# A change to a kernel

A Trainium2 kernel in raw Bass. Each change is traced through the code before it is run; then its result is given, and at the end why.

## The inputs

From the reference program:

~~~python
kernel_name = 'mk_seq_preln_d2_jaxref_r4_8c3e23'
~~~

The reference program's inputs, by name, type and shape:

~~~text
L0_attn_x: float32 [2, 2048, 256]
L0_attn_Wq: float32 [256, 256]
L0_attn_bq: float32 [256]
L0_attn_Wk: float32 [256, 64]
L0_attn_bk: float32 [64]
L0_attn_Wv: float32 [256, 64]
L0_attn_bv: float32 [64]
L0_attn_Wo: float32 [256, 256]
L0_attn_bo: float32 [256]
L0_attn_g1: float32 [256]
L0_attn_b1: float32 [256]
L0_attn_Wf1: float32 [256, 1024]
L0_attn_bf1: float32 [1024]
L0_attn_Wf2: float32 [1024, 256]
L0_attn_bf2: float32 [256]
L0_attn_g2: float32 [256]
L0_attn_b2: float32 [256]
L0_ffn_wqkv: float32 [2, 256, 1536]
L0_ffn_q_scale: float32 [2, 64]
L0_ffn_k_scale: float32 [2, 64]
L0_ffn_wo: float32 [2, 512, 256]
L0_ffn_ln_g: float32 [2, 256]
L0_ffn_ln_b: float32 [2, 256]
L0_ffn_w1: float32 [2, 256, 1364]
L0_ffn_b1: float32 [2, 1364]
L0_ffn_w2: float32 [2, 682, 256]
L0_ffn_b2: float32 [2, 256]
L1_attn_ln_w: float32 [256]
L1_attn_ln_b: float32 [256]
L1_attn_uv_w: float32 [1152, 256]
L1_attn_uv_b: float32 [1152]
L1_attn_gamma: float32 [2, 128]
L1_attn_beta: float32 [2, 128]
L1_attn_w: float32 [255]
L1_attn_o_w: float32 [256, 512]
L1_attn_o_b: float32 [256]
L1_ffn_weight: float32 [256, 256]
L1_ffn_alpha: float32 [1]
L1_ffn_bias: float32 [256]
~~~

## The kernel

This version passes the check below. Parts that the changes do not touch are left out, as marked.

~~~python
import math
from collections import Counter
from contextlib import ExitStack
import numpy as np
import concourse.bass as bass
from concourse import mybir
F32 = mybir.dt.float32
F32R = mybir.dt.float32r
ALU = mybir.AluOpType
ACT = mybir.ActivationFunctionType
AX = mybir.AxisListType
P = 128
D = 256
KC = D // P
# ... lines 15 to 19 left out
A_HEADS, A_KV, A_HD, A_WIN = 16, 4, 16, 64
A_GROUP = A_HEADS // A_KV
A_QK = (A_HEADS + A_KV) * A_HD
# ... lines 23 to 33 left out
def turns(order, steps):
    shifts = [shift for _, _, shift in order]
# ... lines 36 to 42 left out
class Ring:
# ... lines 44 to 48 left out
    def out(self, t, job, cols):
        return self.psum[:, self.banks[self.place[t, job][0]], 0:cols]
# ... lines 51 to 68 left out
    def written(self, t, ins, job):
        ins.then_inc(self.full[self.place[t, job][0]], 1)
    def read(self, t, ins, job):
        ins.then_inc(self.drained[self.place[t, job][0]], 1)
class Slots:
# ... lines 74 to 83 left out
    def out(self, use, cols):
        return self.psum[:, self.place[use][0], 0:cols]
# ... lines 86 to 95 left out
    def written(self, ins, use):
        ins.then_inc(self.full[self.place[use][0]], 1)
    def read(self, ins, use):
        ins.then_inc(self.drained[self.place[use][0]], 1)
# ... lines 100 to 115 left out
def layer_a(nc, io, psum, sem, raw):
# ... lines 117 to 143 left out
    with ExitStack() as ctx:
        def sb(n, shape, dt=F32):
            return ctx.enter_context(nc.sbuf_tensor("a1_" + n, shape, dt))
        ident = sb("ident", [P, P])
# ... lines 148 to 150 left out
        gb = sb("gb", [P, 2, KC])
# ... lines 152 to 174 left out
        x_in = [sb(f"x_in{b}", [P, D]) for b in both]
# ... lines 176 to 220 left out
        jobs.update(turn_f=["f"], up=["u"], down=["y"], setup_a=["sa"], setup_f=["sf"])
        ring = Ring(sem, psum, "a1_ring", range(8), [(t, (job, b)) for name, t, b in turns(order["pe"], NT)
                                                     if name in jobs and (t == 0 or not name.startswith("setup"))
                                                     for job in jobs[name]])
# ... lines 225 to 246 left out
        def _(sp):
            sp.dma_start(gb[:, 0, :], io["a_g1"]).then_inc(gb_in, 16)
            sp.dma_start(gb[:, 1, :], io["a_b1"]).then_inc(gb_in, 16)
            sp.dma_start(ident[:], io["ident"]).then_inc(gb_in, 16)
            def load(t, b):
                if t > 0:
                    sp.wait_ge(xn_ready[b], t)
                sp.dma_start(x_in[b][:], io["x0"][b, t * P:(t + 1) * P, :]).then_inc(x_loaded[b], 16)
            def consts(t, _):
# ... lines 256 to 265 left out
                for k in both:
                    for to in ("Y", "Y1"):
                        sp.dma_start(io[to][k, P - 1:P, :], zero[:]).then_inc(zeroed, 16)
            def load_r(t, _):
# ... lines 270 to 274 left out
                for n, of, at in (("w", "b1_wqkv", 9), ("w1", "b2_w1", 10), ("wo", "b1_wo", 11), ("w2", "b2_w2", 12), ("gb", "b2_gb", 13),
                                  ("b1", "b2_b1", 13)):
                    if t == at:
                        sp.dma_start(raw[n][:], io[of][0]).then_inc(raw_in, 16)
# ... lines 279 to 304 left out
        def _(pool):
# ... lines 306 to 318 left out
            def fill(n):
# ... lines 320 to 322 left out
                out, of = ((line[:, 0:at], w_rev[:, 0:1].broadcast_to([P, at])), (line[:, at:at + C_W], w_rev[:]),
                           (line[:, at + C_W:rest], w_rev[:]),
                           (line[:, rest:], w_rev[:, C_W - 1:C_W].broadcast_to([P, C_LINE - rest])))[n]
                pool.tensor_copy(out, of).then_inc(line_filled, 1)
# ... lines 327 to 331 left out
            def with_bias(t, b):
# ... lines 333 to 336 left out
                pool.tensor_tensor(xh_bo[b][:], xh[b][:], bo[:], ALU.add).then_inc(xb_ready[b], 1)
            def rope_(t, b):
                pool.wait_ge(turned[b], t + 1)
                pool.tensor_tensor(q_cos[b][:], q_cos[b][:], q_sin[b][:], ALU.add).then_inc(rope_ready[b], 1)
# ... lines 341 to 344 left out
            def parts_(t, b):
                pool.wait_ge(rope_ready[b], t + 1)
                ring.wait_last_full(pool, t, ("kT", b))
                rows = q_cos[b][:, A_HEADS * A_HD:].rearrange("p (h d) -> p h d", d=A_HD)
                pool.tensor_copy(parts[b][:, A_HEADS:, 0:2, :].bitcast(F32R),
                                 rows[:, :, None, :].broadcast_to([P, A_KV, 2, A_HD])).then_inc(hi_ready[b], 1)
# ... lines 351 to 353 left out
            def norm_f(t, _):
# ... lines 355 to 361 left out
                pool.tensor_tensor(res[:], res_in[:], b2[:, None, :].broadcast_to([P, BATCH, D]), ALU.add).then_inc(r_own, 1)
                pool.wait_ge(r_own, t + 1)
                pool.tensor_tensor(res[:], res[:], x1[:], ALU.add).then_inc(res_ready, 1)
# ... lines 365 to 370 left out
        def _(act):
# ... lines 372 to 375 left out
            for c in range(KC):
                act.activation(shift_rows[:, c, :], ones[:], ACT.Copy, scale=gb[:, 1, c:c + 1]).then_inc(rows_ready, 1)
            act.wait_ge(wqkv_in, 32)
            for c in range(KC):
                act.activation(w_hi[:, c, :], wqkv[:, c, :], ACT.Copy, scale=gb[:, 0, c:c + 1]).then_inc(w_hi_ready, 1)
# ... lines 381 to 399 left out
            def parts_(t, b):
                act.wait_ge(rope_ready[b], t + 1)
                ring.wait_last_full(act, t, ("qb", b))
                rows = q_cos[b][:, 0:A_HEADS * A_HD].rearrange("p (h d) -> p h d", d=A_HD)
                act.activation(parts[b][:, 0:A_HEADS, 0:4:2, :].bitcast(F32R),
                               rows[:, :, None, :].broadcast_to([P, A_HEADS, 2, A_HD]), ACT.Copy).then_inc(hi_ready[b], 1)
# ... lines 406 to 415 left out
            def exps(t, b, ms):
                for n, m in enumerate(ms):
                    act.wait_ge(top_ready[ms[0]][b], 2 * t + n + 1)
                    for j in range(4):
                        h = 4 * m + j
                        ins = act.activation(probs[b][:, h, :], probs[b][:, h, :], ACT.Exp,
                                             bias=neg_top[b][:, h:h + 1], scale=float(A_HD) ** -0.5)
# ... lines 423 to 461 left out
        def _(dve):
# ... lines 463 to 514 left out
            def rope_(t, b):
# ... lines 516 to 518 left out
                rows = ring.out(t, ("qkv", b), A_QK)
# ... lines 520 to 530 left out
            def parts_(t, b):
                dve.wait_ge(hi_ready[b], 2 * t + 2)
                rows = q_cos[b][:].rearrange("p (h d) -> p h d", d=A_HD)
# ... lines 534 to 572 left out
            def out(t, b):
                ring.wait_full(dve, t, ("wo", b))
                dve.wait_ge(xb_ready[b], t + 1)
                dve.wait_ge(xn_f_ready, t)
                dve.wait_ge(res_ready, t)
                ring.read(t, dve.tensor_tensor(x1[:, b, :], ring.out(t, ("wo", b), D), xh_bo[b][:], ALU.add), ("wo", b))
            def moments_f(t, _):
# ... lines 580 to 587 left out
                dve.tensor_scalar(var_f[:], mv_f[:, :, 1], EPS, None, ALU.add).then_inc(var_f_ready, 1)
# ... lines 589 to 610 left out
            def moments_y(t, _):
# ... lines 612 to 619 left out
                dve.tensor_scalar(var_y[:], mv_y[:, :, 1], EPS, None, ALU.add).then_inc(var_y_ready, 1)
# ... lines 621 to 632 left out
        def _(pe):
# ... lines 634 to 712 left out
            def values(t, b):
                pe.wait_ge(v_moved[b], 16 * t)
                pe.wait_ge(v_shifted[b], 16 * t + 16)
                for n in range(2):
# ... lines 717 to 720 left out
                    for h in range(8 * n, 8 * n + 8):
                        for half, v in ((0, v_back[b]), (1, v_now[b])):
                            rows = slice(A_WIN * half, A_WIN * half + A_WIN)
# ... lines 724 to 734 left out
            def out(t, b):
                if ring.apart(t, ("oT", b), ("wo", b)):
                    ring.wait_drained(pe, t, ("oT", b))
                ring.wait_bank(pe, t, ("wo", b))
                for c in range(KC):
                    ins = pe.matmul(ring.out(t, ("wo", b), D), oT[b][:, c, :], wo[:, c, :], start=(c == 0), stop=(c == KC - 1))
                ring.written(t, ins, ("wo", b))
# ... lines 742 to 776 left out
def layer_b(nc, io, psum, sem, raw, early):
# ... lines 778 to 819 left out
    with ExitStack() as ctx:
        def sb(n, shape, dt=F32):
            return ctx.enter_context(nc.sbuf_tensor(f"{name}_sb_{n}", shape, dt))
# ... lines 823 to 826 left out
        def over(n, at, shape):
            return nc.alloc_sbuf_tensor_at(f"{name}_{n}", shape, F32, offset=at)
        ident, ident_place = early["ident"], sb("ident", [P, P])
# ... lines 830 to 846 left out
        w_raw0, wo_raw0, w1_raw0, w2_raw0, gb, b1_raw = (raw[n] for n in ("w", "wo", "w1", "w2", "gb", "b1"))
# ... lines 848 to 893 left out
        jobs.update(turn_f=["f"], up=["w"], down=["y"], bias=["bias"])
        ring = Ring(sem, psum, f"{name}_ring", range(8), [(t, (job, b)) for stage, t, b in turns(order["pe"], steps)
                                                          if stage in jobs and (stage != "bias" or t == 0)
                                                          for job in jobs[stage]])
# ... lines 898 to 916 left out
        def tile_rows(a, t, b, cols=slice(0, D), back=0):
            at = (t % NT + 1) * P - back
            return a[b, at:at + P, cols]
        with ExitStack() as prepare:
# ... lines 921 to 930 left out
            def _(sp):
                for b in both:
                    sp.dma_start(h_in[b][:, 0:P], tile_rows(io["Y"], 0, b, slice(0, P))).then_inc(h_loaded[b], 16)
                    sp.dma_start(h_in[b][:, P:D], tile_rows(io["Y"], 0, b, slice(P, D), 1)).then_inc(h_loaded[b], 16)
# ... lines 935 to 943 left out
            def _(act):
# ... lines 945 to 947 left out
                for c in range(KC):
                    act.activation(w1_hi[:, c, :], w1_raw0[:, c, :], ACT.Copy, scale=gb[:, 0, c:c + 1]).then_inc(raw_hi, 1)
# ... lines 950 to 952 left out
            def _(dve):
# ... lines 954 to 968 left out
                dve.tensor_tensor(b1[:, 0, :], psum[:, 0, 0:n_in], b1_raw[:], ALU.add).then_inc(bias_done, 1)
# ... lines 970 to 978 left out
        def next_part(n):
            if n < 3:
                col = (1, 0, 2)[n]
# ... lines 982 to 985 left out
        def _(sp):
# ... lines 987 to 996 left out
            def residual(t, b):
                ring.wait_last_drained(sp, t, ("wo", b))
                if t >= NT:
                    sp.wait_ge(y2_stored[b], 16 * (t - NT + 1))
                sp.dma_start(res[b][:], tile_rows(io["Y"], t, b)).then_inc(res_loaded[b], 16)
            def load_f(t, b):
# ... lines 1003 to 1013 left out
                sp.dma_start(x_f[:, b, 0:P], tile_rows(io["Y1"], t, b, slice(0, P))).then_inc(f_loaded[b], 16)
                sp.dma_start(x_f[:, b, P:D], tile_rows(io["Y1"], t, b, slice(P, D), 1)).then_inc(f_loaded[b], 16)
# ... lines 1016 to 1028 left out
            def out(t, b):
                ring.wait_drained(sp, t, ("wo", b))
                sp.dma_start(tile_rows(io["Y1"], t, b), y1[b][:]).then_inc(stored[b], 16)
# ... lines 1032 to 1034 left out
            def swap(t, n):
                if t == NT:
                    raw, job = next_part(n)[0], (("k", 1), ("q", 1), ("v", 1), ("wo", 0), ("y", 1))[n]
                    col = (1, 0, 2)[n] if n < 3 else 0
# ... lines 1039 to 1043 left out
            def swap_f(t, m):
                if t == NT:
                    cols = slice(2 * m * P, (2 * m + 2) * P)
                    ring.wait_full(sp, t - 1, ("w", m))
                    sp.dma_start(w1_next[:, :, cols], io["b2_w1"][1][:, :, cols]).then_inc(next_f_in[m], 16)
# ... lines 1049 to 1057 left out
        def _(pool):
            pool.wait_ge(consts_ready, 9)
            def rope_(t, _):
                pool.wait_ge(rope_loaded, 16 * t + 16)
                for b in both:
                    for of in turned:
                        pool.wait_ge(of[b], t)
# ... lines 1065 to 1073 left out
            def project_k(t, b):
# ... lines 1075 to 1080 left out
                pool.tensor_tensor(k, k, qk_sin[b][:, 1, :, :], ALU.add).then_inc(sum_qk[b], 1)
# ... lines 1082 to 1084 left out
            def project_q(t, b):
                pool.wait_ge(turned[0][b], t + 1)
                q = qk_cos[b][:, 0, :, :]
                pool.tensor_tensor(q, q, qk_sin[b][:, 0, :, :], ALU.add).then_inc(qk_ready[b], 1)
# ... lines 1089 to 1107 left out
        def _(act):
            act.wait_ge(consts_ready, 9)
            def load(t, b):
# ... lines 1111 to 1115 left out
                act.dma_start(h_in[b][:, 0:P], tile_rows(io["Y"], t, b, slice(0, P))).then_inc(h_loaded[b], 16)
                act.dma_start(h_in[b][:, P:D], tile_rows(io["Y"], t, b, slice(P, D), 1)).then_inc(h_loaded[b], 16)
# ... lines 1118 to 1191 left out
            def swap_f(t, m):
                if t == NT:
                    act.wait_ge(next_f_in[m], 16)
                    cols = slice(2 * m * P, (2 * m + 2) * P)
# ... lines 1196 to 1202 left out
        def _(dve):
# ... lines 1204 to 1281 left out
            def out(t, b):
                ring.wait_full(dve, t, ("wo", b))
                dve.wait_ge(res_loaded[b], 16 * t + 16)
                dve.wait_ge(stored[b], 16 * t)
                ring.read(t, dve.tensor_tensor(y1[b][:], ring.out(t, ("wo", b), D), res[b][:], ALU.add), ("wo", b))
            def moments(t, _):
# ... lines 1288 to 1294 left out
                dve.tensor_scalar(var[:], mv[:, :, 1], EPS, None, ALU.add).then_inc(var_ready, 1)
# ... lines 1296 to 1323 left out
            def bias(t, _):
                if t == 0:
                    ring.wait_full(dve, t, ("bias", 0))
                    ring.read(t, dve.tensor_tensor(b1[:, 1, :], ring.out(t, ("bias", 0), n_in), b1[:, 1, :], ALU.add), ("bias", 0))
                    ring.wait_drained(dve, t, ("bias", 0))
                    dve.sem_inc(early_done, 1)
            def swap_f(t, m):
                if t == NT:
                    cols = slice(2 * m * P, (2 * m + 2) * P)
# ... lines 1333 to 1343 left out
        def _(pe):
            pe.wait_ge(consts_ready, 9)
            def bias(t, _):
                if t == 0:
                    pe.wait_ge(early_in, 16)
                    ring.wait_bank(pe, t, ("bias", 0))
# ... lines 1350 to 1433 left out
            def turn_o(t, b):
# ... lines 1435 to 1438 left out
                for c in range(pairs):
                    ins = pe.transpose(ring.out(t, ("oT", b), 512)[:, c * P:(c + 1) * P], o_n[b][:, c * P:(c + 1) * P], ident[:])
                ring.written(t, ins, ("oT", b))
            def out(t, b):
                if ring.apart(t, ("oT", b), ("wo", b)):
                    ring.wait_drained(pe, t, ("oT", b))
                if t == NT:
                    pe.wait_ge(next_lo, 4)
                ring.wait_bank(pe, t, ("wo", b))
                for c in range(pairs):
                    ins = product3(pe, ring.out(t, ("wo", b), D), oT_hi[b][:, c, :], oT_lo[b][:, c, :], wo_hi[:, c, :],
                                   wo_lo[:, c, :], c == 0, c == pairs - 1)
                ring.written(t, ins, ("wo", b))
            def turn_f(t, _):
                pe.wait_ge(xn_ready, t + 1)
                ring.wait_bank(pe, t, ("f", 0))
                for c in range(KC):
                    for b in both:
                        ins = pe.transpose(ring.out(t, ("f", 0), 512)[:, c * 256 + b * P:c * 256 + (b + 1) * P],
                                           xn[:, b, c * P:(c + 1) * P], ident[:])
                ring.written(t, ins, ("f", 0))
            def up(t, m):
# ... lines 1461 to 1469 left out
                ring.written(t, ins, ("w", m))
            def down(t, b):
# ... lines 1472 to 1474 left out
                tok = slice(b * P, (b + 1) * P)
# ... lines 1476 to 1480 left out
                ring.written(t, ins, ("y", b))
            in_turns(order["pe"], steps, {"bias": bias, "turn_h": turn_h, "project_k": project_k, "project_q": project_q,
                                      "project_v": project_v, "turn_qk": turn_qk, "scores": scores, "scores2": scores2,
                                      "turn_p": turn_p, "turn_p2": turn_p2, "values": values, "turn_o": turn_o, "out": out,
                                      "turn_f": turn_f, "up": up, "down": down})
# ... lines 1486 to 1492 stand in the diff
C_CHUNKS = SEQ // C_CHUNK
C_TILES = BATCH * C_CHUNKS * NT
C_EARLY = {"ident": (P,), "w_raw": (KC, C_PROJ), "b_v_raw": (C_E,), "d_w": (KC, D), "rows": (2 * D,), "x_in": (2, D), "y_in": (2, D), "gb": (2, KC)}
C_LINE = 2 * SEQ
C_SPAN = (SEQ - P) + (SEQ - C_CHUNK) + C_CHUNK
def layer_c(nc, io, psum, sem, early):
    LAG, AHEAD, RING = 3, 3, 3
    last_chunk = LAG + (C_CHUNKS - 1) * NT // 2
    first_slot, last_slot = -4, LAG + C_TILES // 2
    narrow, outputs = (0, 1, 2, 7), (3, 4, 5, 6)
    def step_in(slot):
        for b, begin in enumerate((0, last_chunk)):
            if 0 <= slot - begin < C_STEPS:
                return [C_STEPS * b + slot - begin]
        return []
# ... lines 1508 to 1510 left out
    def pe_order():
        for slot in range(first_slot, last_slot):
            for n in range(2):
# ... lines 1514 to 1516 left out
                if n == 1:
                    for step in step_in(slot + 1):
                        yield "turn_h", step
                        if step == 0:
                            yield "shifts", 0
# ... lines 1522 to 1526 left out
                if n == 0:
                    for step in step_in(slot):
                        yield "base", step
                        yield "u", (step, 0)
                        yield "u", (step, 1)
            for step in step_in(slot):
# ... lines 1533 to 1538 left out
    def bank_uses():
        slot_banks = tuple(range(8))
        for stage, at in pe_order():
            if stage == "scores":
                slot_banks = narrow
            if stage == "values":
                if at % NT == 0:
                    for e in range(C_EC):
                        yield ("o", (at // NT, e)), outputs
            elif stage == "shifts":
                yield ("shifts", 0), slot_banks
                yield ("shifts", 1), slot_banks
            else:
                yield (stage, at), slot_banks
    with ExitStack() as ctx:
        def sb(n, shape, dt=F32):
            return ctx.enter_context(nc.sbuf_tensor(f"c1_{n}", shape, dt))
        def over(n, at, shape, dt=F32):
            return nc.alloc_sbuf_tensor_at(f"c1_{n}", shape, dt, offset=at)
        def here():
            return -(-nc.sbuf_base // 32) * 32
        ident, ident_place = early["ident"], sb("ident", [P, P])
        late_at, late = here(), sb("late", [P, 8 * D + 8 * D])
        early_place = sb("early", [P, 4 * D + 8])
        v_lo_at, v_lo = here(), sb("v_lo", [P, NT, C_E], F32R)
        kern_at, kern_lo = here(), [sb(f"kern_lo{n}", [P, C_CHUNK], F32R) for n in range(RING)]
        v_hi = sb("v_hi", [P, NT, C_E], F32R)
        qk_hi, qk_lo = sb("qk_hi", [P, 2, SEQ], F32R), sb("qk_lo", [P, 2, SEQ], F32R)
        w_hi, w_lo = sb("w_hi", [P, KC, C_PROJ], F32R), sb("w_lo", [P, KC, C_PROJ], F32R)
# ... lines 1568 to 1574 stand in the diff
        x2 = [sb(f"x2{k}", [P, 2, D]) for k in range(2)]
        xn = sb("xn", [P, 2, D])
        r_out = [sb(f"r_out{k}", [P, 2, D]) for k in range(2)]
        rope = sb("rope", [P, 2, C_STEP])
        stats, mv, var, rstd = sb("stats", [P, 2, 6]), sb("mv", [P, 2, 2]), sb("var", [P, 2, 2]), sb("rstd", [P, 2, 2])
        hT_hi = [sb(f"hT_hi{k}", [P, KC, C_STEP], F32R) for k in range(2)]
        hT_lo = [sb(f"hT_lo{k}", [P, KC, C_STEP], F32R) for k in range(2)]
        base = sb("base", [P, 2, C_STEP])
        turned = sb("turned", [P, 2, 2, C_STEP])
        u_out = sb("u_out", [P, C_EC, C_STEP])
        y_stats, y_mv, y_var, y_rstd = sb("y_stats", [P, 4, 6]), sb("y_mv", [P, 4, 2]), sb("y_var", [P, 4]), sb("y_rstd", [P, 4])
        kern_hi = [sb(f"kern_hi{n}", [P, C_CHUNK], F32R) for n in range(RING)]
        v_act = over("v_act", v_lo_at, [P, NT, C_E])
        kern = [over(f"kern{n}", kern_at + 4 * n * C_CHUNK, [P, C_CHUNK]) for n in range(RING)]
        u_in, yT_hi = over("u_in", late_at, [P, C_EC, C_CHUNK]), over("yT_hi", late_at, [P, KC, C_CHUNK], F32R)
        yT_lo = over("yT_lo", late_at + 4096, [P, KC, C_CHUNK], F32R)
        x3, x_out = over("x3", late_at + 8192, [P, 4, D]), over("x_out", late_at + 12288, [P, 4, D])
        b_v_raw = over("b_v_raw", late_at + 10240, [P, C_E])
# ... lines 1593 to 1599 stand in the diff
             "consts_ready", "x_loaded", "summed", "var_ready", "rstd_ready", "xn_ready", "h_hi_ready", "rope_in", "rotated",
             "turned_ready", "q_hi_ready", "q_lo_ready", "v_lo_ready", "r_ready", "u_stored", "scaled", "pool_own"))
        r_stored = [sem(f"c1_r_stored{k}") for k in range(2)]
        (row_in, later_in, rows_ready, w_hi_ready, w_ready, b_ready, bias_in, dve_setup) = (
            sem(f"c1_{n}") for n in ("row_in", "later_in", "rows_ready", "w_hi_ready", "w_ready", "b_ready",
# ... lines 1605 to 1610 left out
        def step_rows(a, n, pad=0):
            at = pad + n % C_STEPS * C_STEP
            return a[n // C_STEPS][at:at + C_STEP, :].rearrange("(w p) d -> p w d", p=P)
# ... lines 1614 to 1619 left out
        def step_cols(n):
            return slice(n % C_STEPS * C_STEP, (n % C_STEPS + 1) * C_STEP)
        @block.sync
        def _(sp):
            def load(n):
                if n > 0:
                    sp.wait_ge(summed, n)
                    sp.dma_start(x_in[:], step_rows(io["X"], n)).then_inc(x_loaded, 16)
                    sp.dma_start(y_in[:], step_rows(io["Y"], n, P)).then_inc(x_loaded, 16)
                if n == 0:
                    sp.dma_start(rope[:], io["c_rope"][:, 0, :, :]).then_inc(rope_in, 16)
                    for dst, src in ((b_raw[:], io["c_b_col"]), (b_v_raw[:], io["c_b_v"].partition_broadcast(P)),
                                     (gamma[:], io["c_gamma"]), (beta[:], io["c_beta"]),
                                     (o_b[:], io["c_o_b"].partition_broadcast(P))):
                        sp.dma_start(dst, src).then_inc(row_in, 16)
                if n == 2:
                    toeplitz = bass.AP(tensor=io["LINE"].tensor, offset=P - 1, ap=[[C_LINE - 1, P], [1, C_SPAN]])
                    sp.dma_start(bias[:, 0:C_SPAN], toeplitz).then_inc(bias_in, 16)
            def u(n):
                ring.wait_drained(sp, ("u", (n, 0)))
                ring.wait_drained(sp, ("u", (n, 1)))
                sp.dma_start(io["U"][n // C_STEPS][:, :, step_cols(n)], u_out[:]).then_inc(u_stored, 16)
            def next_rope(n):
                if n + 1 < BATCH * C_STEPS:
                    sp.wait_ge(rotated, n + 1)
                    sp.dma_start(rope[:], io["c_rope"][:, (n + 1) % C_STEPS, :, :]).then_inc(rope_in, 16)
            def residual(n):
                sp.wait_ge(r_ready, n + 1)
                sp.dma_start(step_rows(io["R"], n), r_out[n % 2][:]).then_inc(r_stored[n % 2], 16)
            def steps_of(g):
                return C_STEPS * (g // C_CHUNKS) + C_CHUNK // C_STEP * (g % C_CHUNKS + 1)
# ... lines 1651 to 1662 left out
                    ring.wait_full(sp, ("turn_y", (g - 1, 1)))
                sp.dma_start(x3[:], chunk_rows(io["R"], g)).then_inc(r_in_done, 16)
            def store(g):
                for n in range(2):
# ... lines 1667 to 1679 stand in the diff
                        if i % NT == 11:
                            load_r(i // NT)
                        if i % NT == 12:
                            load_u(i // NT)
# ... lines 1684 to 1690 left out
        def _(pool):
# ... lines 1692 to 1698 left out
            def sum_(n):
# ... lines 1700 to 1704 left out
                pool.tensor_tensor(x2[n % 2][:], x_in[:], y_in[:], ALU.add).then_inc(summed, 1)
# ... lines 1706 to 1708 left out
            def residual(n):
                pool.wait_ge(xn_ready, n + 1)
                if n == 0:
                    pool.wait_ge(row_in, 80)
                r = r_out[n % 2]
                pool.tensor_tensor(r[:], x2[n % 2][:], r[:], ALU.add).then_inc(pool_own, 1)
                pool.wait_ge(pool_own, n + 1)
                pool.tensor_tensor(r[:], r[:], o_b[:, None, :].broadcast_to([P, 2, D]), ALU.add).then_inc(r_ready, 1)
            def base_(n):
                pool.wait_ge(rotated, n + 1)
                pool.tensor_tensor(turned[:, :, 0, :], turned[:, :, 0, :], turned[:, :, 1, :], ALU.add).then_inc(turned_ready, 1)
# ... lines 1720 to 1723 left out
            def add_bias(g):
# ... lines 1725 to 1727 left out
                pool.tensor_tensor(x_out[:], x3[:], d_bias[:, None, :].broadcast_to([P, 4, D]), ALU.add).then_inc(biased, 1)
# ... lines 1729 to 1738 left out
            for slot in range(first_slot, last_slot):
                tile(tile_in(slot, 0) + AHEAD - 1)
                for n in step_in(slot):
                    base_(n)
                for n in step_in(slot + 2):
                    moments(n)
                for n in step_in(slot + 1):
                    residual(n)
                for n in step_in(slot + 3):
# ... lines 1748 to 1752 left out
        def _(act):
            for dst, src in ((d_w[:], io["d_w"]), (alpha[:], io["d_alpha"].partition_broadcast(P)),
# ... lines 1755 to 1757 left out
            for c in range(KC):
                act.activation(shift_rows[:, c, :], ones[:], ACT.Copy, scale=gb[:, 1, c:c + 1]).then_inc(rows_ready, 1)
            for c in range(KC):
                act.activation(w_hi[:, c, :], w_raw[:, c, :], ACT.Copy, scale=gb[:, 0, c:c + 1]).then_inc(w_hi_ready, 1)
# ... lines 1762 to 1765 left out
                act.activation(hT_hi[n % 2][:], ring.out(("turn_h", n), 512).rearrange("p (c q) -> p c q", c=KC), ACT.Copy)\
                   .then_inc(h_hi_ready, 1)
            def base_(n):
                if n == 0:
# ... lines 1770 to 1778 stand in the diff
                    act.wait_ge(q_lo_ready, n)
                for k in range(2):
                    for a in range(2):
                        ins = act.activation(turned[:, k, a, :], base[:, a, :], ACT.Identity, bias=beta[:, k, a:a + 1],
                                             scale=gamma[:, k, a:a + 1])
                ins.then_inc(scaled, 1)
            def u(n, m):
                if n > 0 and m == 0:
                    act.wait_ge(u_stored, 16 * n)
                ring.wait_full(act, ("u", (n, m)))
                for k in (2 * m, 2 * m + 1):
                    ins = act.activation(u_out[:, k, :], ring.out(("u", (n, m)), 512)[:, (k % 2) * C_STEP:(k % 2 + 1) * C_STEP],
                                         ACT.Silu, bias=b_col[:, k:k + 1])
                ring.read(ins, ("u", (n, m)))
            def v(n, w):
# ... lines 1794 to 1796 left out
                act.activation(v_act[:, 2 * (n % C_STEPS) + w, :], ring.out(("v", (n, w)), C_E), ACT.Silu)
                ring.read(act.activation(v_hi[:, 2 * (n % C_STEPS) + w, :], ring.out(("v", (n, w)), C_E), ACT.Silu), ("v", (n, w)))
# ... lines 1799 to 1815 left out
            for slot in range(first_slot, last_slot):
                for n in step_in(slot - 1):
                    v(n, 1)
                tile(tile_in(slot, 0) + AHEAD - 1)
                for n in step_in(slot):
# ... lines 1821 to 1824 left out
                for n in step_in(slot + 1):
                    turn_h(n)
                for n in step_in(slot):
# ... lines 1828 to 1832 left out
        def _(dve):
            own = Links(dve, dve_own)
            dve.wait_ge(consts_ready, 5)
            def moments(n):
# ... lines 1837 to 1843 left out
                dve.tensor_scalar(var[:, :, 0], mv[:, :, 1], EPS, None, ALU.add)
                dve.tensor_scalar(var[:, :, 1], mv[:, :, 1], 1.0 + EPS, EPS * EPS, ALU.mult, ALU.add).then_inc(var_ready, 1)
# ... lines 1846 to 1853 left out
                        ins = dve.tensor_scalar(out[:, w, :], x2[n % 2][:, w, :], mv[:, w, 0:1], rstd[:, w, k:k + 1],
                                                ALU.subtract, ALU.mult)
                ins.then_inc(xn_ready, 1)
            def weights():
                for c in range(KC):
# ... lines 1859 to 1868 stand in the diff
                dve.sem_inc(b_ready, 2)
                dve.tensor_copy(b_rows[:], b_v_raw[:]).then_inc(b_ready, 1)
                dve.wait_ge(b_ready, 3)
                dve.tensor_tensor(b_rows[32:64, :], b_v_raw[32:64, :], b_rows[32:64, :].bitcast(F32), ALU.subtract).then_inc(b_ready, 1)
            def signs():
                setup = Links(dve, dve_setup)
                dve.wait_ge(later_in, 64)
                setup.link(dve.tensor_reduce(total[:], d_w[:], AX.XY, ALU.add, apply_absolute_value=True))
# ... lines 1877 to 1881 left out
                setup.link(dve.tensor_scalar(above[:], d_w[:], delta[:, 0:1], None, ALU.is_gt))
                setup.link(dve.tensor_scalar(below[:], d_w[:], delta[:, 1:2], None, ALU.is_lt))
# ... lines 1884 to 1903 left out
            def kern_of(i):
# ... lines 1905 to 1910 left out
                ring.read(dve.scalar_tensor_tensor(out=kern[i % RING][:], in0=ring.out(("scores", i), C_CHUNK),
                                                   scalar=float(C_S) ** -0.5, in1=bias[:, at:at + C_CHUNK],
                                                   op0=ALU.mult, op1=ALU.add), ("scores", i))
# ... lines 1914 to 1922 left out
            def add_residual(g, n):
                dve.wait_ge(r_in_done, 16 * g + 16)
                ring.wait_full(dve, ("project", (g, n)))
                ring.read(dve.tensor_tensor(x3[:, 2 * n:2 * n + 2, :],
                                            ring.out(("project", (g, n)), 2 * D).rearrange("p (w d) -> p w d", w=2),
                                            x3[:, 2 * n:2 * n + 2, :], ALU.add), ("project", (g, n)))
                ring.wait_drained(dve, ("project", (g, n)))
                dve.sem_inc(x3_ready, 1)
            def y_moments(g, _):
# ... lines 1932 to 1937 left out
                dve.tensor_scalar(y_var[:], y_mv[:, :, 1], EPS, None, ALU.add).then_inc(y_var_ready, 1)
# ... lines 1939 to 1948 left out
            def out(g, n):
                ring.wait_full(dve, ("ternary", (g, n)))
                ring.read(dve.scalar_tensor_tensor(
                    out=x_out[:, 2 * n:2 * n + 2, :], in0=ring.out(("ternary", (g, n)), 2 * D).rearrange("p (w d) -> p w d", w=2),
                    scalar=alpha[:, 0:1], in1=x_out[:, 2 * n:2 * n + 2, :], op0=ALU.mult, op1=ALU.add), ("ternary", (g, n)))
# ... lines 1954 to 1963 left out
            for slot in range(first_slot, last_slot):
                tile(tile_in(slot, 0) + AHEAD - 1)
                for n in step_in(slot - 1):
                    v_parts(n, 0)
                    v_parts(n, 1)
                for n in step_in(slot + 1):
# ... lines 1970 to 1972 left out
                for n in step_in(slot):
                    base_(n)
                for n in step_in(slot + 2):
                    moments(n)
# ... lines 1977 to 1982 stand in the diff
                        signs()
            end = C_TILES // NT - 1
            for stage, n in [(gate, 0), (add_residual, 0), (add_residual, 1), (y_moments, 0), (y_norm, 0), (turn_y, 0),
                             (turn_y, 1), (out, 0), (out, 1)]:
                stage(end, *([] if stage is gate else [n]))
        @block.tensor
        def _(pe):
            pe.wait_ge(consts_ready, 5)
# ... lines 1991 to 1999 stand in the diff
                for c in range(KC):
                    ins = pe.matmul(ring.out(("shifts", 1), C_E), shift_rows[:, c, :], w_raw[:, c, C_E:2 * C_E],
                                    start=(c == 0), stop=(c == KC - 1))
                ring.written(ins, ("shifts", 1))
            def total_(_):
                pe.wait_ge(dve_setup, 1)
                ring.wait_bank(pe, ("total", 0))
                ring.written(pe.matmul(ring.out(("total", 0), 1), ones[:], total[:], start=True, stop=True), ("total", 0))
            def turn_h(n):
                pe.wait_ge(xn_ready, n + 1)
                ring.wait_bank(pe, ("turn_h", n))
                for c in range(KC):
                    for w in range(2):
                        ins = pe.transpose(ring.out(("turn_h", n), 512)[:, c * C_STEP + w * P:c * C_STEP + (w + 1) * P],
                                           xn[:, w, c * P:(c + 1) * P], ident[:])
                ring.written(ins, ("turn_h", n))
            def columns(n, job, part, col):
                for c in range(KC):
                    ins = product3(pe, ring.out(job, 512)[:, part * C_STEP:(part + 1) * C_STEP], w_hi[:, c, col:col + P],
                                   w_lo[:, c, col:col + P], hT_hi[n % 2][:, c, :], hT_lo[n % 2][:, c, :], c == 0, c == KC - 1)
                return ins
            def base_(n):
                ring.wait_drained(pe, ("turn_h", n))
# ... lines 2023 to 2031 stand in the diff
                for k in (2 * m, 2 * m + 1):
                    ins = columns(n, ("u", at), k % 2, k * P)
                ring.written(ins, ("u", at))
            def v(at):
# ... lines 2036 to 2039 left out
                tok = slice(w * P, (w + 1) * P)
                pe.matmul(ring.out(("v", at), C_E), e0[:], b_rows[:], start=True, stop=False)
                for c in range(KC):
                    ins = product3(pe, ring.out(("v", at), C_E), hT_hi[n % 2][:, c, tok], hT_lo[n % 2][:, c, tok],
                                   w_hi[:, c, C_E:2 * C_E], w_lo[:, c, C_E:2 * C_E], False, c == KC - 1)
                ring.written(ins, ("v", at))
            def scores(i):
                g, j = i // NT, i % NT
                row, t = g // C_CHUNKS, g % C_CHUNKS
                if i < NT or j == 0:
                    pe.wait_ge(q_lo_ready, C_STEPS * row + max(C_CHUNK // C_STEP * (t + 1), j // 2 + 1))
# ... lines 2051 to 2053 left out
                keys = slice(j * P, (j + 1) * P)
                queries = slice(t * C_CHUNK, (t + 1) * C_CHUNK)
                ins = product3(pe, ring.out(("scores", i), C_CHUNK), qk_hi[:, 1, keys], qk_lo[:, 1, keys],
                               qk_hi[:, 0, queries], qk_lo[:, 0, queries], True, True)
                ring.written(ins, ("scores", i))
            def values(i):
# ... lines 2060 to 2063 left out
                for e in range(C_EC):
                    if j == 0:
                        ring.wait_bank(pe, ("o", (g, e)))
                    cols = slice(e * P, (e + 1) * P)
                    ins = product3(pe, ring.out(("o", (g, e)), C_CHUNK), v_hi[:, j, cols], v_lo[:, j, cols],
                                   kern_hi[i % RING][:], kern_lo[i % RING][:], j == 0, j == NT - 1)
                    if j == NT - 1:
                        ring.written(ins, ("o", (g, e)))
                if j < NT - 1:
                    ins.then_inc(pv_done, 1)
                else:
                    ring.wait_full(pe, ("o", (g, C_EC - 1)))
                    pe.sem_inc(pv_done, 1)
            def project(at):
                g, n = at
                ring.wait_bank(pe, ("project", at))
                for w in range(2):
                    for e in range(C_EC):
# ... lines 2082 to 2111 left out
def tables():
# ... lines 2113 to 2139 left out
    rope = np.stack([np.concatenate([np.cos(ang)] * 2), np.concatenate([-np.sin(ang), np.sin(ang)])], 1).astype(f)
    rope = rope.reshape(P, 2, C_STEPS, C_STEP).transpose(0, 2, 1, 3)
    c["c_rope"] = np.ascontiguousarray(np.concatenate([rope, rope[:, :1]], 1))
    return c
SCRATCH = {"X": (BATCH, SEQ, D), "Y": (BATCH, P + SEQ, D), "Y1": (BATCH, P + SEQ, D),
           "LINE": (P, C_LINE), "U": (BATCH, P, C_EC, SEQ), "R": (BATCH, SEQ, D)}
def build(nc, arrays):
# ... lines 2147 to 2150 left out
    with ExitStack() as ctx:
        psum = ctx.enter_context(nc.psum_tensor("psum", [P, 8, BANK], F32))
        early = placed(nc, "c1", -(-nc.sbuf_base // 32) * 32, C_EARLY)
# ... lines 2154 to 2160 left out
def rows(w):
    n, m = w.shape[-2:]
    return np.ascontiguousarray(np.swapaxes(w.reshape(w.shape[:-2] + (n // P, P, m)), -3, -2))
def cols(v):
    return np.ascontiguousarray(np.swapaxes(v.reshape(v.shape[:-1] + (-1, P)), -2, -1))
def swapped(a):
    half = a.shape[-1] // 2
    return np.concatenate([a[..., half:], a[..., :half]], -1)
# ... lines 2169 to 2171 left out
def gates_and_values(w):
    pad = np.zeros(w.shape[:-1] + (B_FC * P - B_HID,), w.dtype)
    a, g = (np.concatenate([part, pad], -1).reshape(w.shape[:-1] + (B_FC, P)) for part in (w[..., :B_HID], w[..., B_HID:]))
    return np.stack([g, a], -2).reshape(w.shape[:-1] + (2 * B_FC * P,))
def layout(i):
    a, f, c, d = ({k[len(p):]: v for k, v in i.items() if k.startswith(p)} for p in (
        "L0_attn_", "L0_ffn_", "L1_attn_", "L1_ffn_"))
    uv_w, uv_b = c["uv_w"].T, c["uv_b"]
    w2_pad = np.zeros((B_LAYERS, B_FC * P - B_HID, D), np.float32)
    arrays = {
        "x0": a["x"],
        "a_wqkv": rows(np.concatenate([paired(a["Wq"]), paired(a["Wk"]), a["Wv"]], 1)),
        "a_bqkv": np.concatenate([paired(a["bq"]), paired(a["bk"]), a["bv"]]),
        "a_wo": rows(a["Wo"]), "a_bo": a["bo"], "a_g1": cols(a["g1"]), "a_b1": cols(a["b1"]),
        "a2_w1": rows(a["Wf1"]), "a2_w2": rows(a["Wf2"]), "a2_b1": cols(a["bf1"]), "a2_b2": a["bf2"].reshape(1, D),
        "a2_gb": np.stack([cols(a["g2"]), cols(a["b2"])], 1),
        "b1_wqkv": rows(f["wqkv"]), "b1_wo": rows(f["wo"]),
        "b1_scale": np.concatenate([f["q_scale"], f["k_scale"], swapped(f["q_scale"]), swapped(f["k_scale"])], -1),
# ... lines 2190 to 2197 stand in the diff
        "c_gb": np.stack([cols(c["ln_w"]), cols(c["ln_b"])], 1),
        "c_o_b": c["o_b"], "c_w_rev": c["w"][::-1].reshape(1, C_W), "c_wo": rows(c["o_w"].T),
        "d_w": rows(d["weight"].T), "d_alpha": d["alpha"], "d_bias": d["bias"],
    }
# ... lines 2202 to 2211 left out
~~~

## The check

Each version is built for the chip and then run in the instruction-level simulator with its race detector on. The run must end, and the outputs must be finite and agree with the reference within bounds. A version can fail by a data race, a semaphore race, a deadlock, NaN or inf, wrong values, a read of memory that it has not written, or a refusal by the build. The simulator fills memory that was never written with NaN and refuses most reads of bytes that still belong to an earlier tile.

## Change 1, to the kernel above

~~~diff
--- before.py
+++ after.py
@@ -1486,7 +1486,8 @@
 C_E, C_S = 512, 128
 C_EC = C_E // P
 C_W = 2 * P - 1
-C_PROJ = 2 * C_E + 2 * C_S
+C_PROJ = 2 * C_E + C_S
+HALF = C_S // 2
 C_STEP = 2 * P
 C_STEPS = SEQ // C_STEP
 C_CHUNK = 512
@@ -1568,7 +1569,7 @@
         b_rows, e0 = sb("b_rows", [P, C_E], F32R), sb("e0", [P, P], F32R)
         bias = sb("bias", [P, C_LINE])
         o_b, wo = sb("o_b", [P, D]), sb("wo", [P, C_EC, D])
-        gamma, beta, b_col = sb("gamma", [P, 2, 2]), sb("beta", [P, 2, 2]), sb("b_col", [P, C_EC + 2])
+        gamma, beta, b_col = sb("gamma", [P, 2, 2]), sb("beta", [P, 2, 2]), sb("b_col", [P, C_EC + 1])
         w_sign, d_bias, alpha = sb("w_sign", [P, KC, D], F32R), sb("d_bias", [P, D]), sb("alpha", [P, 1])
         power = sb("power", [P, 4])
         x_in, y_in, gb, w_raw = (early[n] for n in ("x_in", "y_in", "gb", "w_raw"))
@@ -1593,7 +1594,7 @@
         d_w, above, below = (over(n, late_at + at, [P, KC, D]) for n, at in (("d_w", 12288), ("above", 0), ("below", 2048)))
         shift_rows = over("shift_rows", late_at + 15360, [P, KC, P])
         ones, total, delta = over("ones", kern_at, [P, P]), over("total", kern_at + 512, [P, 1]), over("delta", kern_at + 544, [P, 2])
-        b_raw = over("b_raw", kern_at + 608, [P, C_EC + 2])
+        b_raw = over("b_raw", kern_at + 608, [P, C_EC + 1])
         ring = Slots(sem, psum, "c_ring", list(bank_uses()))
         (consts_ready, x_loaded, summed, var_ready, rstd_ready, xn_ready, h_hi_ready, rope_in, rotated, turned_ready, q_hi_ready,
          q_lo_ready, v_lo_ready, r_ready, u_stored, scaled, pool_own) = (sem(f"c1_{n}") for n in (
@@ -1667,13 +1668,13 @@
                     ring.wait_drained(sp, ("ternary", (g, n)))
                 sp.dma_start(chunk_rows(io["out"], g), x_out[:]).then_inc(stored, 16)
             for slot in range(first_slot, last_slot):
+                for n in step_in(slot):
+                    next_rope(n)
+                    u(n)
+                for n in step_in(slot + 1):
+                    residual(n)
                 for n in step_in(slot + 4):
                     load(n)
-                for n in step_in(slot + 1):
-                    residual(n)
-                for n in step_in(slot):
-                    u(n)
-                    next_rope(n)
                 for k in range(2):
                     i = tile_in(slot, k)
                     if 0 <= i < C_TILES:
@@ -1770,9 +1771,9 @@
                     act.wait_ge(b_ready, 3)
                     act.wait_ge(row_in, 80)
                 ring.wait_full(act, ("base", n))
-                for k in range(2):
-                    ins = act.activation(base[:, k, :], ring.out(("base", n), 512)[:, k * C_STEP:(k + 1) * C_STEP], ACT.Silu,
-                                         bias=b_col[:, C_EC + k:C_EC + k + 1])
+                act.activation(base[:, 0, :], ring.out(("base", n), C_STEP), ACT.Silu, bias=b_col[:, C_EC:C_EC + 1])
+                for to, of in ((slice(0, HALF), slice(HALF, C_S)), (slice(HALF, C_S), slice(0, HALF))):
+                    ins = act.activation(base[to, 1, :], ring.out(("base", n), C_STEP)[of, :], ACT.Silu, bias=b_col[of, C_EC:C_EC + 1])
                 ring.read(ins, ("base", n))
                 ring.wait_drained(act, ("base", n))
                 if n > 0:
@@ -1859,10 +1860,11 @@
                     dve.wait_ge(w_hi_ready, c + 1)
                     dve.scalar_tensor_tensor(out=w_lo[:, c, :], in0=w_raw[:, c, :], scalar=gb[:, 0, c:c + 1],
                                              in1=w_hi[:, c, :].bitcast(F32), op0=ALU.mult, op1=ALU.subtract).then_inc(w_ready, 1)
+            def shifts():
                 dve.wait_ge(row_in, 80)
                 ring.wait_full(dve, ("shifts", 0))
                 ring.wait_full(dve, ("shifts", 1))
-                ring.read(dve.tensor_tensor(b_col[:], ring.out(("shifts", 0), C_EC + 2), b_raw[:], ALU.add), ("shifts", 0))
+                ring.read(dve.tensor_tensor(b_col[:], ring.out(("shifts", 0), C_EC + 1), b_raw[:], ALU.add), ("shifts", 0))
                 ring.read(dve.tensor_tensor(b_v_raw[:], ring.out(("shifts", 1), C_E), b_v_raw[:], ALU.add), ("shifts", 1))
                 ring.wait_drained(dve, ("shifts", 0))
                 ring.wait_drained(dve, ("shifts", 1))
@@ -1977,6 +1979,8 @@
                 tile(tile_in(slot, 1) + AHEAD - 1)
                 for n in step_in(slot + 1):
                     turn_h(n)
+                    if n == 0:
+                        shifts()
                 for n in step_in(slot):
                     qk(n)
                     if n == 1:
@@ -1991,9 +1995,9 @@
             def shifts(_):
                 pe.wait_ge(rows_ready, KC)
                 ring.wait_bank(pe, ("shifts", 0))
-                for n, col in enumerate(list(range(0, C_E, P)) + [2 * C_E, 2 * C_E + P]):
+                for n, col in enumerate(list(range(0, C_E, P)) + [2 * C_E]):
                     for c in range(KC):
-                        ins = pe.matmul(ring.out(("shifts", 0), C_EC + 2)[:, n:n + 1], w_raw[:, c, col:col + P], gb[:, 1, c:c + 1],
+                        ins = pe.matmul(ring.out(("shifts", 0), C_EC + 1)[:, n:n + 1], w_raw[:, c, col:col + P], gb[:, 1, c:c + 1],
                                         start=(c == 0), stop=(c == KC - 1))
                 ring.written(ins, ("shifts", 0))
                 ring.wait_bank(pe, ("shifts", 1))
@@ -2023,9 +2027,7 @@
                 if n == 0:
                     pe.wait_ge(w_ready, KC)
                 ring.wait_bank(pe, ("base", n))
-                for k in range(2):
-                    ins = columns(n, ("base", n), k, 2 * C_E + k * P)
-                ring.written(ins, ("base", n))
+                ring.written(columns(n, ("base", n), 0, 2 * C_E), ("base", n))
             def u(at):
                 n, m = at
                 ring.wait_bank(pe, ("u", at))
@@ -2190,8 +2192,8 @@
         "b2_w1": rows(gates_and_values(f["w1"])), "b2_b1": cols(gates_and_values(f["b1"])),
         "b2_w2": rows(np.concatenate([f["w2"], w2_pad], 1)), "b2_b2": f["b2"],
         "b2_gb": np.stack([cols(f["ln_g"]), cols(f["ln_b"])], 2),
-        "c_w": rows(np.concatenate([uv_w, swapped(uv_w[:, 2 * C_E:])], 1)),
-        "c_b_col": cols(np.concatenate([uv_b[:C_E], uv_b[2 * C_E:], swapped(uv_b[2 * C_E:])])),
+        "c_w": rows(uv_w),
+        "c_b_col": cols(np.concatenate([uv_b[:C_E], uv_b[2 * C_E:]])),
         "c_b_v": uv_b[C_E:2 * C_E],
         "c_gamma": np.stack([c["gamma"], swapped(c["gamma"])], 1).transpose(2, 0, 1),
         "c_beta": np.stack([c["beta"], swapped(c["beta"])], 1).transpose(2, 0, 1),
~~~

### Trace

1. Hunks in diff order.
 - `C_PROJ` goes from 1280 to 1152 and `HALF` = 64 is new.
 - `b_col` and `b_raw` go from 6 to 5 columns.
 - The SP slot loop becomes `next_rope`, `u`, `residual`, `load`.
 - ACT `base_` takes one projection and writes its swapped halves across partitions.
 - DVE splits `shifts()` out of `weights()` and calls it after `turn_h(0)`.
 - PE `shifts` runs 5 columns, and PE `base_` runs one `columns` call.
 - `c_w` and `c_b_col` lose their swapped copies.
 - `C_EARLY` is not edited, but it names `C_PROJ`.

2. Column widths. `uv_w` holds u (0 to 511), v (512 to 1023) and base (1024 to 1151): 1152 columns, equal to `C_PROJ`. PE's list is 0, 128, 256, 384, 1024, so five columns go into `ring.out(("shifts", 0), 5)`. `c_b_col` is 640 values, five columns. `b_col[:, C_EC:C_EC + 1]` is column 4, the base bias. The widths agree.

3. ACT `base_`. Plane 0 reads PSUM columns 0 to 255 on all partitions. Plane 1 writes `base[0:64, 1]` from partitions 64 to 127 and `base[64:128, 1]` from 0 to 63. Does the bias follow the input? It is `b_col[of]`, the partitions of the input, so each half carries its own bias. The old swapped weights produced just this half exchange. Starts are 0 and 64, on dim 0. ACT reads PSUM and writes SBUF, both of which the Trainium skill's PSUM page allows it. `ring.read` sits on the last of three activations, and `ring.wait_drained(act, ...)` follows before the reads of `base`; ACT is strict FIFO by the skill. PE writes columns 0 to 255 only, and only these are read.

4. SP order. Could the later `load` starve anything? At slot -4 only `load(0)` runs; at -3, `load(1)` waits `summed` 1; at -1, `residual(0)` and then `load(3)`; at 0, `next_rope(0)` waits `rotated` 1, `u(0)` waits both drains, then `residual(1)` and `load(4)`. Step 4's data is needed by the sum that the pool runs from `step_in(slot + 3)`, at slot 1 at the earliest. `next_rope(0)` needs `rotated`, made from the rope that `load(0)` brought in. No cycle shows in the printed lines.

5. DVE `shifts()`. PE issues `turn_h` 0 and then `shifts` in slot -1, where DVE now waits after its own `turn_h(0)`. `row_in` reaches 5 × 16 = 80 from `load(0)`. ACT needs `b_ready` 3 at `base_(0)`, in slot 0, after DVE's slot -1. The move agrees with PE's order.

6. Placement. `C_EARLY` is placed from the aligned base by `placed(nc, "c1", ..., C_EARLY)`; its body is left out, but the constants of layer C show the layout it must give. `w_raw` was 2 × 1280 × 4 = 10240 bytes per partition. After `ident`, the old offsets counted from `late_at` are:
 - `w_raw` 0 to 10240
 - `b_v_raw` 10240 to 12288
 - `d_w` 12288 to 14336
 - `rows` 14336 to 16384
 - `x_in` from 16384
 These equal the constants `late_at + 10240` for `b_v_raw` and `12288` for `d_w`. The end, 16384, equals the size of `late`, 16 × 256 × 4. `x_in`, `y_in` and `gb` then take 2048 + 2048 + 16 bytes inside `early_place`, whose 4 × 256 + 8 floats are 4128 bytes. So the packing is consecutive, and the reservation mirrors it.

7. New placement. `w_raw` is 2 × 1152 × 4 = 9216 bytes. Everything behind it moves down 1024 bytes: `b_v_raw` 9216, `d_w` 11264, `rows` 13312, `x_in` 15360 to 17408, `y_in` 17408 to 19456, `gb` 19456 to 19472. The sizes `late` and `early_place`, and the `over` offsets, stay. Layer C takes `x_in`, `y_in`, `gb` and `w_raw` from `early`, so it uses the moved addresses.

8. Who else owns 15360 to 16384? `shift_rows = over("shift_rows", late_at + 15360, [P, KC, P])` is 2 × 128 × 4 = 1024 bytes: exactly 15360 to 16384, the bytes of `x_in[:, 0, :]`. `x_out`, at 12288 with 4 × 256 × 4 = 4096 bytes, also ends at 16384, so its last row block `x_out[:, 3, :]` is the same 1024 bytes. Formerly both ended where `x_in` began.

9. Does a line order those accesses? `load(n)` transfers `x_in` only for n > 0, so step 0's data must be in place already. ACT writes `shift_rows` at its start under `rows_ready`, and the pool reads `x_in[:]` in `sum_(0)` with `summed`. The printed lines show no wait that puts ACT's write after that read, and were it first, it would destroy the input. The opening waits of ACT and pool are left out.

10. The next access is independent of those openings. `load(1)` on SP waits `summed` 1 only, then writes `x_in`, over `shift_rows`, in slot -3. PE reads `shift_rows[:, c, :]` for `("shifts", 1)` after `turn_h` 0, in slot -1, after waiting `rows_ready`. Neither waits for the other: the load waits for the sum, and PE's `rows_ready` was raised before. Could `load(2)` order it? It also waits only on `summed`. The DMA write and the PE read thus meet unordered.

11. Later, `add_bias` on the pool and `out` on DVE write `x_out`, and SP stores it, while `load(n)` refills `x_in` for later steps with a wait on `summed` alone. `x_out[:, 3, :]` and `x_in[:, 0, :]` overlap there too, though which load coincides depends on unprinted scheduling.

12. Weighing. The projection, half swap, bias columns and queue order hold. The fault is the unedited layout around `late`: shrinking `w_raw` pulls `x_in` 1024 bytes into `shift_rows` and `x_out`. Wrong values follow as well, but the unordered accesses between ACT or PE and the SP load or pool read come first, early in layer C. The forecast is a data race in SBUF.

Verdict before the run: it fails with a data race (chance of passing: 5 in 100).

### Result

The version failed with a data race.

~~~text
RaceCondition: Single-core race (core 0)
WRITE(c1_shift_rows_37886) without proper synchronization with prior op READ(c1_x_in_54) which is Pool instruction #683, but this WRITE is only synchronized with Pool instructions through #682.
Prior Instruction I-38146 :  PL TensorTensor wait:S[c1_consts_ready]>=5 out=[dt.float32@c1_x20_set:[[512, 128], [1, 512]]] in=[dt.float32@c1_x_in_54_set:[[512, 128], [1, 512]], dt.float32@c1_y_in_55_set:[[512, 128], [1, 512]]] op=AluOpType.add  update:S[c1_summed]++1
Current Instruction I-38636 : ACT Activation wait:S[c1_consts_ready]>=5 out=[dt.float32@c1_shift_rows_37886_set:[[256, 128], [1, 128]]] in=[dt.float32@c1_ones_37887_set:[[128, 128], [1, 128]], 0, dt.float32@c1_gb_56_set+2:[[4, 128], [1, 1]], 0] func=ActivationFunctionType.Copy  update:S[c1_rows_ready]++1
~~~

## Trying a fix

Step 9 found it: ACT's write of `c1_shift_rows_37886` (I-38636) meets the pool's read of `c1_x_in_54` (I-38146, Pool #683; synchronized only through #682). The narrower `C_PROJ` started it; the repair returns 1024 bytes behind `w_raw`, which restores every later offset.

~~~diff
--- before.py
+++ after.py
@@ -1494,5 +1494,6 @@
 C_CHUNKS = SEQ // C_CHUNK
 C_TILES = BATCH * C_CHUNKS * NT
-C_EARLY = {"ident": (P,), "w_raw": (KC, C_PROJ), "b_v_raw": (C_E,), "d_w": (KC, D), "rows": (2 * D,), "x_in": (2, D), "y_in": (2, D), "gb": (2, KC)}
+C_EARLY = {"ident": (P,), "w_raw": (KC, C_PROJ), "gap": (KC, C_S), "b_v_raw": (C_E,), "d_w": (KC, D), "rows": (2 * D,), "x_in": (2, D),
+           "y_in": (2, D), "gb": (2, KC)}
 C_LINE = 2 * SEQ
 C_SPAN = (SEQ - P) + (SEQ - C_CHUNK) + C_CHUNK
~~~

`w_raw` ends at 9216 and `gap` at 10240, so `x_in` begins at 16384 again, behind `shift_rows` and `x_out`. The space total equals the former one. The risk is that the left-out body of `placed` treats its keys specially, or that the moved `shifts()`, the new SP order or the half exchange hides a second fault. The printed waits of those three agree, so a pass is likely. Chance of passing: 86 in 100.

The patched version passed the check.

The run confirms the added `gap` and that the moved `shifts()`, new SP order and half exchange pass with it; no run tested those hunks alone, nor was the patched version run on a chip. It cures the fault by separating the bytes and adds no wait. It gives up the 1024 bytes per partition that the narrower `w_raw` no longer needs. That `placed` packs consecutively remains an inference about left-out lines.

## Why change 1 failed

The rule is that a write must be synchronized with an earlier read of the same bytes by another engine. It is the race detector's, and the Trainium skill's architecture page calls engines independent and unsynchronized access to the same memory a real hazard, so a chip would be exposed too (not run). Before the change no wait protected these lines: `x_in` simply began where `shift_rows` ended.

The trace in hindsight. Step 8 decided it, with the 1024 shared bytes; step 9 then named the pair in the message. Step 6 guessed the body of `placed`; the message's overlap and the passing run support that packing. Step 9 rested on unprinted opening waits, and the message settles them: both instructions wait on `consts_ready` >= 5, and the ACT write is not ordered after the Pool read. Step 11's timing rested on left-out lines. Step 10's pair, the SP load against PE's read, and step 11's `x_out[:, 3, :]` overlap are not in the message; both need `x_in` below 16384, so the patched version has neither.

To carry over. When a change alters a constant that sizes one member of a consecutively packed region, recompute the offset of every member behind it and compare each with the fixed offsets of buffers laid over the same region. Where two now share bytes, look for a wait that orders their accesses.
